# A change to a kernel

A Trainium2 kernel in raw Bass. Each change is traced through the code before it is run; then its result is given, and at the end why.

## The inputs

From the reference program:

~~~python
kernel_name = 'mk_sandwich_d1_jaxref_r8_8b7ca4'
~~~

The reference program's inputs, by name, type and shape:

~~~text
L0_attn_x: float32 [8, 512, 128]
L0_attn_w_qkv: float32 [192, 128]
L0_attn_w_proj: float32 [128, 128]
L0_attn_q_gain: float32 [16]
L0_ffn_centroids: float32 [8, 128]
L0_ffn_ln_g: float32 [8, 128]
L0_ffn_ln_b: float32 [8, 128]
L0_ffn_W1: float32 [8, 128, 512]
L0_ffn_b1: float32 [8, 512]
L0_ffn_W2: float32 [8, 512, 128]
L0_ffn_b2: float32 [8, 128]
~~~

## The kernel

This version passes the check below. Parts that the changes do not touch are left out, as marked.

~~~python
import concourse.bass as bass
from concourse import mybir
from contextlib import ExitStack
F32 = mybir.dt.float32
BF16 = mybir.dt.bfloat16
I32 = mybir.dt.int32
U32 = mybir.dt.uint32
ALU = mybir.AluOpType
ACT = mybir.ActivationFunctionType
AX = mybir.AxisListType
P = 128
BATCHES, SEQ, DIM = 8, 512, 128
HEADS, KV, HD = 16, 4, 8
REP = HEADS // KV
TB = SEQ // P
TILES = BATCHES * TB
QK = (HEADS + KV) * HD
QKV = QK + KV * HD
GROUP = 64
EXPERTS, FF = 8, 512
# ... lines 21 to 31 stand in the diff
ROW_X, ROW_U, ROW_R, ROW_ID, ROW = 0, DIM, 2 * DIM, 2 * DIM + 1, 2 * DIM + 2
TOKENS = BATCHES * SEQ
CAP = TOKENS + P
SORTED = TOKENS // P + EXPERTS - 1
STEP = 3
STEPS = SORTED // STEP
NO_TOKEN = 1 << 20
T_ID, T_TRI, T_COS, T_SIN = 0, 128, 256, 256 + TB * QK
# ... lines 40 to 42 left out
T_ALL = T_S + SORTED
# ... lines 44 to 46 left out
PRO, FIRST, LOOP, LAST, END = range(5)
# ... lines 48 to 54 left out
def base(per_phase, phase, i):
    done = sum(per_phase[p] * MIXED[p] for p in range(phase))
    return done + per_phase[phase] * (i - 1) if phase == LOOP else done
# ... lines 58 to 61 left out
HEADS_IN = {PRO: 0, FIRST: HEADS, LOOP: HEADS, LAST: HEADS, END: 0}
# ... lines 63 to 65 left out
PREP_IN = {PRO: 1, FIRST: 1, LOOP: 1, LAST: 0, END: 0}
# ... lines 67 to 77 left out
def sandwich(nc, x, w_qkv, w_proj, q_gain, centroids, ln_g, ln_b, W1, b1, W2, b2, tables, out):
    rows = nc.dram_tensor("rows_by_expert", [EXPERTS * CAP, ROW], F32).ap()
    out_rows = out.rearrange("b s d -> (b s) d")
    ctx = ExitStack()
    with ctx:
        def sb(name, shape, dt=F32):
            return ctx.enter_context(nc.sbuf_tensor(name, shape, dt))
        def sem(name):
            return ctx.enter_context(nc.semaphore(name))
        table = sb("table", [P, T_ALL])
# ... lines 88 to 90 left out
        ident_b = sb("ident_b", [P, P], BF16)
        tri_b = sb("tri_b", [P, P], BF16)
        ones_b = sb("ones_b", [P, P], BF16)
        x_all = sb("x_all", [P, TILES, DIM])
# ... lines 95 to 98 left out
        b2_all = sb("b2_all", [P, EXPERTS * DIM])
# ... lines 100 to 102 left out
        cent_t = sb("cent_t", [P, EXPERTS])
        rows8 = sb("rows8", [EXPERTS * FB, 4, P])
# ... lines 105 to 112 stand in the diff
        stats = sb("stats", [P, TILES, 6])
        x_mv = sb("x_mv", [P, TILES, 2])
        x_rstd = sb("x_rstd", [P, TILES])
        xn = sb("xn", [P, TB, DIM])
        xnt = sb("xnt", [P, SEQ])
        qk = sb("qk", [P, TB, QK])
# ... lines 119 to 124 stand in the diff
        kt = sb("kt", [KROWS, SEQ], BF16)
        yt = sb("yt", [P, SEQ])
        ya = sb("ya", [P, TB, HEADS, HD + 1])
# ... lines 128 to 154 left out
        w_scb = sb("w_scb", [64, NWB * 2], BF16)
        w_th = sb("w_th", [64, NWB * 2])
# ... lines 157 to 184 stand in the diff
        plan_ones = carve(EXPERTS)[0:1, :]
        plan_start = carve(EXPERTS)[0:1, :]
        plan_past = carve_plan(SORTED, EXPERTS + 1)
# ... lines 188 to 191 left out
        ps = ctx.enter_context(nc.psum_tensor("ps", [P, 4096], F32))
        BANK = 512
# ... lines 194 to 200 left out
        pool_set = sem("pool_set")
# ... lines 202 to 209 left out
        exp_done = sem("exp_done")
# ... lines 211 to 215 left out
        xn_ready = sem("xn_ready")
        x_var = sem("x_var")
# ... lines 218 to 225 stand in the diff
        ysq_ready = sem("ysq_ready")
        y_ms_ready = sem("y_ms_ready")
# ... lines 228 to 238 left out
        filled = sem("filled")
        block = ctx.enter_context(nc.Block())
# ... lines 241 to 246 stand in the diff
            with eng.Fori(0, LOOPS // 2) as pair:
                body(LOOP, 2 * pair + 1, 1)
                body(LOOP, 2 * pair + 2, 0)
            body(LAST, BATCHES - 1, 1)
            body(END, BATCHES, 0)
        srt_loaded = [sem(f"srt_loaded_{t}") for t in range(2 * STEP)]
        w1_moved = [sem(f"w1_moved_{t}") for t in range(2 * STEP)]
        sxn_ready = sem("sxn_ready")
# ... lines 255 to 259 left out
        ub_ready = sem("ub_ready")
        y_added = sem("y_added")
# ... lines 262 to 268 stand in the diff
        y_aggr_done = sem("y_aggr_done")
        y_normed = sem("y_normed")
        class Turn:
            def __init__(self, n, half, uses=None):
                self.n, self.half, self.at = n, half, half * STEP
                self.uses = n // 2 + 1 if uses is None else uses
            def later(self, by):
                return Turn(self.n + by, (self.half + by) % 2, self.uses + (self.half + by) // 2)
            def starts(self, n):
                return isinstance(self.n, int) and self.n < n
        def each_step(eng, body, ahead=0):
            for n in range(3):
                body(Turn(n, n % 2))
            with eng.Fori(0, (STEPS - 3) // 2 - ahead) as pair:
                body(Turn(2 * pair + 3, 1, pair + 2))
                body(Turn(2 * pair + 4, 0, pair + 3))
            for n in range(STEPS - 2 * ahead, STEPS):
                body(Turn(n, n % 2))
# ... lines 287 to 307 stand in the diff
            if k:
                return misc_value(phase, i, f"Y{YT_ORDER[phase][k - 1]}")
            return base(MISC, phase, i)
        @block.sync
        def _(sp):
# ... lines 313 to 316 left out
            sp.dma_start(w_raw3[:, 0:3, :], wq_v).then_inc(loaded_w, 16)
            sp.dma_start(w_raw3[:, 3:5, :], wp_v).then_inc(loaded_w, 16)
            sp.dma_start(x_all[:, 0:TB, :], x_v[:, 0:TB, :]).then_inc(loaded_x, 16)
            sp.dma_start(table[:], tables).then_inc(loaded_t, 16)
            sp.dma_start(x_all[:, TB:2 * TB, :], x_v[:, TB:2 * TB, :]).then_inc(loaded_t, 16)
            sp.dma_start(gain[:], q_gain.unsqueeze(0).to_broadcast([P, HEADS])).then_inc(loaded_t, 16)
            sp.dma_start(rows8[0:EXPERTS, 0, :], centroids).then_inc(loaded_t, 16)
            sp.dma_start(rows8[0:EXPERTS, 1, :], ln_g).then_inc(loaded_t, 16)
            sp.dma_start(rows8[0:EXPERTS, 2, :], ln_b).then_inc(loaded_t, 16)
            sp.dma_start(rows8[:, 3, :], b1.rearrange("e (f p) -> (e f) p", p=P)).then_inc(loaded_t, 16)
            sp.dma_start(x_all[:, 2 * TB:, :], x_v[:, 2 * TB:, :]).then_inc(loaded_moe, 16)
            sp.dma_start(w1[:].rearrange("p (e f) -> p e f", e=EXPERTS),
                         W1.rearrange("e d f -> d e f")).then_inc(loaded_moe, 16)
            sp.dma_start(w2[:].rearrange("p (e c d) -> p e c d", e=EXPERTS, c=FB),
# ... lines 331 to 337 stand in the diff
                           + sum(DRAINED_BY[s] == "dve" for s in ORDER[phase][:ORDER[phase].index("P4") + 1]))
                if phase == LOOP:
                    sp.wait_ge(scores_ready, base(HEADS_IN, phase, i))
                for n in range(len(Q_PART)):
                    sp.dma_start(q_op[HD * n:HD * n + HD, 1 - half, :, :], qt[:, Q_PART[n], :]
                                 ).then_inc(ops_loaded, 16)
                    sp.dma_start(k_op[HD * n:HD * n + HD, 1 - half, :, :],
                                 kt[32 * K_PART[n]:32 * K_PART[n] + 32, :]).then_inc(ops_loaded, 16)
            iterations(sp, move)
            sp.wait_ge(plan_ready, 1)
            for e in range(EXPERTS):
                first = sp.value_load(fill_i[0:1, e:e + 1], min_val=0, max_val=EXPERTS * CAP - P)
                sp.dma_start(rows[bass.ds(first, P), :], fill[:]).then_inc(filled, 16)
            sp.wait_ge(filled, 16 * EXPERTS)
# ... lines 352 to 388 stand in the diff
            def link(ins):
                done[0] += 1
                ins.then_inc(step_pool, 1)
# ... lines 392 to 400 stand in the diff
                           channel_multiplier=1).then_inc(pool_set, 1)
            nc.gpsimd.memset(fill[:, 0:ROW_ID], 0.0).then_inc(pool_set, 1)
            nc.gpsimd.memset(fill[:, ROW_ID:ROW].bitcast(I32), NO_TOKEN).then_inc(pool_set, 1)
            def rsqrt(out_ap, in_ap, scale, eps, n, signal):
                link(nc.gpsimd.tensor_scalar(out_ap, in_ap, scale, eps, ALU.mult, ALU.add))
                settle()
                exponent = minus_half[:, 0:n]
                if len(out_ap.shape) == 3:
                    exponent = exponent.rearrange("p (a b) -> p a b", a=out_ap.shape[1])
                nc.gpsimd.tensor_tensor(out_ap, out_ap, exponent, ALU.pow).then_inc(signal, 1)
            def body(phase, i, half):
                if phase == LOOP:
                    pool.sem_clear(step_pool)
                    done[0] = 0
                prep, post = PREP_IN[phase], POST_IN[phase]
                p_now = base(PREP_IN, phase, i) + 1
# ... lines 417 to 420 left out
                def mask(h):
                    n = base(HEADS_IN, phase, i) + h + 1
                    hold(pool, exp_done, n)
                    for first, step, blocks in DIAG:
                        a = probs[:, h % (2 * REP), first:first + P]
                        v = bass.AP(a.tensor, a.offset, [a.ap[0], [step, blocks], [1, P]])
                        nc.gpsimd.affine_select(out=v, in_=v, compare_op=ALU.is_ge, fill=0.0, base=0,
                                                pattern=[[0, blocks], [1, P]], channel_multiplier=-1
                                                ).then_inc(masked, 1)
# ... lines 430 to 437 stand in the diff
                    nc.gpsimd.tensor_tensor(ysq[:], yv, yv, ALU.mult).then_inc(ysq_ready, 1)
                def rms_y():
                    hold(pool, y_ms_ready, o_now)
# ... lines 441 to 453 left out
                def scatter():
                    hold(pool, slot_ready, o_now)
                    for t in range(TB):
                        nc.gpsimd.indirect_dma_start(
                            out=rows, out_offset=bass.IndirectOffsetOnAxis(ap=slot[:, t:t + 1], axis=0),
# ... lines 459 to 466 stand in the diff
                if phase == FIRST:
                    side[13] = [lambda: x_stats(2, 2 * TB, TILES)]
# ... lines 469 to 475 left out
        def sorted_act(act):
            act.wait_ge(plan_ready, 1)
            def body(s):
                ex = experts_of(act, s)
                for t in range(STEP):
                    act.wait_ge(h_ps_ready, s.n * STEP + t + 1)
                    if not s.starts(2):
                        act.wait_ge(y_ps_ready, (s.n - 2) * STEP + t + 1)
                    for f in range(FB):
                        o = (2 + t) * BANK + f * P
                        nc.scalar.activation(hid[:, s.at + t, f * P:(f + 1) * P], ps[:, o:o + P], ACT.Relu,
                                             bias=b1_t[:, bass.ds(ex[t] * FB + f, 1)]).then_inc(hid_ready, 1)
            each_step(act, body)
        @block.scalar
        def _(act):
            def body(phase, i, half):
                def copy_y(g):
                    n = base(YT_IN, phase, i) + YT_ORDER[phase].index(g) + 1
                    act.wait_ge(pv_done, n)
                    if not (isinstance(n, int) and n == 1):
                        act.wait_ge(misc_ready, prev_y(phase, i, g))
                    nc.scalar.copy(yt[:], y_ps).then_inc(yt_copied, 1)
                def exp(h):
                    n = base(HEADS_IN, phase, i) + h
                    act.wait_ge(scores_ready, n + 1)
                    if h % REP == 0 and not (phase == FIRST and h < 2 * REP):
                        act.wait_ge(pv_done, (i * KV + h // REP) - 1)
                    s0 = (h % 2) * 3 * BANK
                    nc.scalar.activation(probs[:, h % (2 * REP), :], ps[:, s0:s0 + SCORES], ACT.Exp
                                         ).then_inc(exp_done, 1)
                def drain(step, dst):
                    act.wait_ge(misc_ready, misc_value(phase, i, step))
                    nc.scalar.copy(dst, misc_ps).then_inc(drained["act"], 1)
                for h in range(HEADS):
                    if h % REP == 0:
                        g = (h // REP - 2) % KV
                        if g in YT_ORDER[phase]:
                            copy_y(g)
                    if HEADS_IN[phase]:
                        exp(h)
                    if h == 2 and PREP_IN[phase]:
                        drain("P0", xnt[:])
                    if h == 7 and POST_IN[phase]:
                        drain("O0", ynt[:])
                    if h == 12 and POST_IN[phase]:
                        drain("O2", xnt[:])
            iterations(act, body)
            sorted_act(act)
        def sorted_pe(pe):
            pe.wait_ge(plan_ready, 1)
            def turn(s):
                if not s.starts(2):
                    pe.wait_ge(sxt_ready, (s.n - 1) * STEP)
                for t in range(STEP):
                    pe.wait_ge(sxn_ready, s.n * STEP + t + 1)
                    o = s.half * BANK + t * P
                    nc.tensor.transpose(ps[:, o:o + P], sxn[:, s.at + t, :], ident).then_inc(sxt_ps_ready, 1)
            def body(s):
                ex = experts_of(pe, s)
                for t in range(STEP):
                    pe.wait_ge(sxt_ready, s.n * STEP + t + 1)
                    pe.wait_ge(w1_moved[s.at + t], 16 * s.uses)
                    if not s.starts(1):
                        pe.wait_ge(hid_ready, FB * ((s.n - 1) * STEP + t + 1))
                    for f in range(FB):
                        o = (2 + t) * BANK + f * P
# ... lines 542 to 548 stand in the diff
                    if t == 0 and not s.starts(2):
                        pe.wait_ge(y_added, (s.n - 1) * STEP)
                    o = (5 + s.half) * BANK + t * P
                    for f in range(FB):
                        last = nc.tensor.matmul(ps[:, o:o + P], hid[:, s.at + t, f * P:(f + 1) * P],
                                                w2[:, bass.ds((ex[t] * FB + f) * DIM, DIM)],
                                                start=(f == 0), stop=(f == FB - 1))
                    last.then_inc(y_ps_ready, 1)
# ... lines 557 to 559 left out
        def _(pe):
            pe.wait_ge(w_ready, 1)
            pe.wait_ge(loaded_t, 16 * 7)
            for a in range(NWB):
                nc.tensor.transpose(ps[:, a * 64:a * 64 + 64], w_f[:, a * P:(a + 1) * P], ident[0:64, 0:64])
            for a in range(3):
# ... lines 566 to 571 stand in the diff
                    if phase == PRO and k == 0:
                        return
                    e, v = drained_value(phase, i, k)
                    pe.wait_ge(drained[e], v)
                def scores(h):
                    n = base(HEADS_IN, phase, i) + h
                    if h == 0:
                        pe.wait_ge(ops_loaded, (i + 1) * 16 * 2 * len(Q_PART))
                    if not (phase == FIRST and h < 2):
                        pe.wait_ge(exp_done, n - 1)
                    for j in range(TB):
                        at0 = (h % 2) * 3 * BANK + SEG[j]
                        last = nc.tensor.matmul(ps[:, at0:at0 + SEQ - P * j],
# ... lines 585 to 587 left out
                    last.then_inc(scores_ready, 1)
                def values(g, j):
# ... lines 590 to 593 left out
                    if j == 0:
                        pe.wait_ge(masked, 2 * REP * (n + 1))
                        if not (isinstance(n, int) and n == 0):
                            pe.wait_ge(yt_copied, n)
                    for hh in range(REP):
                        h = gg * REP + hh
                        c = SEG[j]
                        last = nc.tensor.matmul(y_ps[32 * hh:32 * hh + 32, P * j:SEQ],
# ... lines 602 to 614 left out
                def p_step(k):
# ... lines 616 to 633 left out
                    else:
# ... lines 635 to 642 left out
                        if k == 4:
                            for t in range(TB):
                                o = (TB + t) * P
                                last = nc.tensor.transpose(mb[0:KROWS, o:o + P], k_parts[:, t, :, :].rearrange("p c k -> p (c k)"),
                                                           ident_b[:])
                    last.then_inc(misc_ready, 1)
                def o_step(k):
# ... lines 650 to 654 left out
                    if k == 0:
                        pe.wait_ge(yn_ready, n)
                        for t in range(TB):
                            last = nc.tensor.transpose(m[:, t * P:(t + 1) * P],
                                                       yn[:, t, :, :].rearrange("p h d -> p (h d)"), ident)
                    elif k == 1:
                        pe.wait_ge(drained["act"], acts + 1)
                        for t in range(TB):
                            last = nc.tensor.matmul(m[:, t * P:(t + 1) * P], ynt[:, t * P:(t + 1) * P],
                                                    wt_proj[:], start=True, stop=True)
                    elif k == 2:
                        pe.wait_ge(u_ready, n)
                        for t in range(TB):
                            last = nc.tensor.transpose(m[:, t * P:(t + 1) * P],
                                                       row_out[:, t, ROW_U:ROW_U + DIM], ident)
                    elif k == 3:
                        pe.wait_ge(drained["act"], acts + 2)
                        for t in range(TB):
                            last = nc.tensor.matmul(m[:, t * EXPERTS:(t + 1) * EXPERTS],
                                                    xnt[:, t * P:(t + 1) * P], cent_t[:], start=True, stop=True)
                    else:
                        pe.wait_ge(onehot_ready, n)
                        for t in range(TB + 1):
                            o = m[:, t * EXPERTS:(t + 1) * EXPERTS]
                            for b in range(t):
                                last = nc.tensor.matmul(o, ones_b[:], onehot[:, b, :], start=(b == 0),
                                                        stop=(b == TB - 1))
                            if t < TB:
                                last = nc.tensor.matmul(o, tri_b[:], onehot[:, t, :], start=(t == 0), stop=True)
                    last.then_inc(misc_ready, 1)
                at_head = {1: [(y_turn, 2)], 2: [(p_step, 0)], 3: [(p_step, 1)], 4: [(p_step, 2)],
                           5: [(y_turn, 3)], 7: [(o_step, 0)], 8: [(o_step, 1)], 9: [(y_turn, 0)],
# ... lines 687 to 692 stand in the diff
                    g = h // REP - 1
                    if (phase in (LOOP, LAST)) or (phase == FIRST and g >= 0) or (phase == END and g < 0):
# ... lines 695 to 702 left out
        def make_plan(dve, link, settle):
# ... lines 704 to 744 left out
            mine = plan_mine
# ... lines 746 to 752 left out
            V.tensor_copy(starts_i[:].unsqueeze(2), first).then_inc(plan_ready, 1)
        def sorted_dve(dve):
            V = nc.vector
            dve.wait_ge(plan_ready, 1)
            def normed(s):
                for t in range(STEP):
# ... lines 759 to 766 stand in the diff
                for t in range(STEP):
                    if not s.starts(2):
                        dve.wait_ge(h_ps_ready, (s.n - 2) * STEP + t + 1)
# ... lines 770 to 816 stand in the diff
            done = [0]
            def link(ins):
                done[0] += 1
                ins.then_inc(step_dve, 1)
            def settle():
                dve.wait_ge(step_dve, done[0])
# ... lines 823 to 856 left out
            dve.wait_ge(loaded_t, 16 * 7)
# ... lines 858 to 863 stand in the diff
            link(V.tensor_copy(wt_qkv[:, 0:P].rearrange("p (d h) -> p h d", h=HEADS),
                               ps[:, 0:P].rearrange("p (h d) -> p h d", h=HEADS)))
# ... lines 866 to 872 left out
            link(V.tensor_copy(b1_t[:], ps[:, BANK + 32:BANK + 64]))
            settle()
# ... lines 875 to 883 stand in the diff
                p_now = base(PREP_IN, phase, i) + 1
                o_now = base(POST_IN, phase, i) + 1
# ... lines 886 to 895 left out
                def norm_x():
# ... lines 897 to 902 left out
                    if phase != PRO:
                        dve.wait_ge(misc_ready, base(MISC, phase, i))
                    for t in range(TB):
                        tile = (i + 1) * TB + t
                        ins = V.tensor_scalar(xn[:, t, :].unsqueeze(1), x_all[:, bass.ds(tile, 1), :],
# ... lines 908 to 912 left out
                def drain_y(g):
                    ready(f"Y{g}")
                    src = misc_ps.rearrange("p (t h c) -> p t h c", t=TB, h=REP)[:, :, :, 0:HD + 1]
                    V.tensor_copy(ya[:, :, g * REP:(g + 1) * REP, :], src).then_inc(drained["dve"], 1)
# ... lines 917 to 925 left out
                def after_qkv():
                    settle()
                    dve.wait_ge(drained["dve"], base(BY["dve"], phase, i) + sum(
# ... lines 929 to 933 left out
                    for a, b, n in ((0, H, H), (H, 0, H), (P, P + K, K), (P + K, P, K)):
                        link(V.tensor_tensor(swp[:, :, a:a + n], qk[:, :, b:b + n], sin3[:, :, a:a + n], ALU.mult))
# ... lines 936 to 959 stand in the diff
                    link(V.tensor_copy(parts[:, 0], qk[:]))
# ... lines 961 to 969 left out
                def drain_parts(k):
                    step = f"P{k}"
                    ready(step)
                    if phase != PRO and k == 3:
                        dve.wait_ge(ops_loaded, (i + 1) * 16 * 2 * len(Q_PART))
# ... lines 975 to 978 left out
                    else:
                        link(V.tensor_copy(qt[:, 2, :], src[:, 0:SEQ]))
                        V.tensor_copy(kt[:], src[0:KROWS, SEQ:2 * SEQ]).then_inc(drained["dve"], 1)
# ... lines 982 to 993 left out
                def ln_stats(src, mv, signal):
# ... lines 995 to 997 left out
                    for t in range(TB):
                        ins = V.bn_aggr(mv[:, t, :], zstat[:, t, :])
# ... lines 1000 to 1052 left out
                def place():
# ... lines 1054 to 1058 left out
                    V.tensor_tensor(region[:], region[:], m[:, TB * EXPERTS:(TB + 1) * EXPERTS],
                                    ALU.add).then_inc(drained["dve"], 1)
# ... lines 1061 to 1067 left out
                    dve.wait_ge(drained["dve"], base(BY["dve"], phase, i) + BY["dve"][phase])
                    hold(dve, slot_ready, o_now)
                turns = [(norm_x, prep), (lambda: drain_y(2), phase >= LOOP),
# ... lines 1071 to 1073 left out
                         (drain_proj, post), (split_parts, prep), (lambda: drain_y(0), FIRST <= phase <= LAST),
                         (residual, post), (make_u, post),
# ... lines 1076 to 1081 stand in the diff
                if phase == FIRST:
                    dve.wait_ge(loaded_moe, 64)
# ... lines 1084 to 1126 left out
~~~

## The check

Each version is built for the chip and then run in the instruction-level simulator with its race detector on. The run must end, and the outputs must be finite and agree with the reference within bounds. A version can fail by a data race, a semaphore race, a deadlock, NaN or inf, wrong values, a read of memory that it has not written, or a refusal by the build. The simulator fills memory that was never written with NaN and refuses most reads of bytes that still belong to an earlier tile.

## Change 1, to the kernel above

~~~diff
--- before.py
+++ after.py
@@ -21,11 +21,14 @@
 FB = FF // P
 LN_EPS = 1e-5
 RMS_EPS = 1.1920928955078125e-07
+RSQRT_MAGIC = 0x5F3759DF
 SCALE_MIN = 1.0011717677116394e-08
 PARTS = 3
 Q_PART = [0, 1, 2, 0, 1, 0]
 K_PART = [0, 0, 0, 1, 1, 2]
+SHIFT_ROW = HD * len(Q_PART)
 KROWS = 96
+GAIN_BOUND = 8.0
 SCORES = 1280
 SEG = [0, 512, 1024, 896]
 DIAG = [(0, 512, 3), (896, 0, 1)]
@@ -105,8 +108,9 @@
         gain = sb("gain", [P, HEADS])
         wt_qkv = sb("wt_qkv", [P, QKV])
         wt_proj = sb("wt_proj", [P, DIM])
-        minus_half = sb("minus_half", [P, TB * (HEADS + KV)])
-        q_op = sb("q_op", [KROWS, 2, HEADS, SEQ], BF16)
+        minus_half = sb("minus_half", [P, TILES])
+        q_all = sb("q_all", [P, 2, HEADS, SEQ], BF16)
+        q_op = q_all[0:KROWS]
         k_op = sb("k_op", [KROWS, 2, KV, SEQ], BF16)
         v_op = sb("v_op", [P, 2, TB, KV, 32])
         probs = sb("probs", [P, 2 * REP, SCORES])
@@ -119,6 +123,13 @@
         sq = sb("sq", [P, TB, QK])
         swp = sb("swp", [P, TB, QK])
         ss = sb("ss", [P, TB, HEADS + KV])
+        rs = sb("rs", [P, TB, HEADS + KV])
+        rs_t = sb("rs_t", [P, TB, HEADS + KV])
+        big_f = sb("big_f", [1, 2])
+        big_i = sb("big_i", [1, 1], I32)
+        g_max = sb("g_max", [P, TB, HEADS])
+        g_parts = sb("g_parts", [P, TB, PARTS, HEADS], BF16)
+        g_turned = sb("g_turned", [PARTS * HEADS, SEQ], BF16)
         parts = sb("parts", [P, PARTS, TB, QK], BF16)
         k_parts = sb("k_parts", [P, TB, PARTS, KV * HD], BF16)
         qt = sb("qt", [P, PARTS, SEQ], BF16)
@@ -157,28 +168,31 @@
         experts_i = sb("experts_i", [1, SORTED], I32)
         starts_i = sb("starts_i", [1, SORTED], I32)
         w1_tile = sb("w1_tile", [P, 2 * STEP, FF])
-        ids = sb("ids", [P, STEP], I32)
+        ids = sb("ids", [P, 2 * STEP], I32)
         n_tok = sb("n_tok", [P, EXPERTS])
         n_int = sb("n_int", [1, EXPERTS], I32)
         fill_i = sb("fill_i", [1, EXPERTS], I32)
         n_tiles = sb("n_tiles", [1, EXPERTS])
         end_t = sb("end_t", [1, EXPERTS])
         fill = sb("fill", [P, ROW])
-        pflat = probs[:, :, :].rearrange("p a b -> p (a b)")
-        at = [0]
-        def carve(n):
-            at[0] += n
-            return pflat[:, at[0] - n:at[0]]
-        srt = carve(2 * STEP * ROW).rearrange("p (k c) -> p k c", c=ROW)
-        sxn = carve(2 * STEP * P).rearrange("p (k c) -> p k c", c=P)
-        sxt = carve(2 * STEP * P).rearrange("p (k c) -> p k c", c=P)
-        hid = carve(2 * STEP * FF).rearrange("p (k c) -> p k c", c=FF)
-        ub = carve(2 * STEP * P).rearrange("p (k c) -> p k c", c=P)
-        y_s = carve(STEP * P).rearrange("p (k c) -> p k c", c=P)
-        res = carve(2 * STEP * P).rearrange("p (k c) -> p k c", c=P)
-        y_stat = carve(STEP * 6).rearrange("p (k c) -> p k c", c=6)
-        y_mv = carve(STEP * 2).rearrange("p (k c) -> p k c", c=2)
-        y_rstd = carve(STEP)
+        free = [x_all[:].rearrange("p a b -> p (a b)"),
+                q_all[:].rearrange("p a h s -> p (a h s)").bitcast(F32)]
+        at = [0, 0]
+        def carve(n, where=1):
+            at[where] += n
+            return free[where][:, at[where] - n:at[where]]
+        def by_tile(n, width, where=1):
+            return carve(n * width, where).rearrange("p (k c) -> p k c", c=width)
+        srt = probs[:].rearrange("p a b -> p (a b)")[:, 0:SORTED * ROW].rearrange("p (k c) -> p k c", c=ROW)
+        hid = by_tile(2 * STEP, FF, 0)
+        sxn = by_tile(2 * STEP, P, 0)
+        sxt = by_tile(2 * STEP, P)
+        ub = by_tile(2 * STEP, P)
+        y_s = by_tile(2 * STEP, P)
+        res = by_tile(2 * STEP, P)
+        y_stat = by_tile(STEP, 6)
+        y_mv = by_tile(2 * STEP, 2)
+        y_rstd = carve(2 * STEP)
         def carve_plan(rows_n, n):
             a = carve(rows_n * n)[0:1, :]
             return a.rearrange("p (s e) -> p s e", e=n)
@@ -218,8 +232,14 @@
         x_rstd_ready = sem("x_rstd_ready")
         qk_copied = sem("qk_copied")
         qk_sq = sem("qk_sq")
-        qk_ss = sem("qk_ss")
-        qk_rstd = sem("qk_rstd")
+        gain_checked = sem("gain_checked")
+        guard_scores = sem("guard_scores")
+        guard_read = sem("guard_read")
+        guard_step = sem("guard_step")
+        guard_parts = sem("guard_parts")
+        guard_turned = sem("guard_turned")
+        guard_copied = sem("guard_copied")
+        guard_loaded = sem("guard_loaded")
         parts_ready = sem("parts_ready")
         ops_loaded = sem("ops_loaded")
         yn_ready = sem("yn_ready")
@@ -241,6 +261,9 @@
         def hold(eng, signal, value):
             eng.wait_ge(signal, value)
             eng.sem_inc(passed, 1)
+        def gain_is_big(eng):
+            eng.wait_ge(gain_checked, 1)
+            return eng.value_load(big_i[0:1, 0:1], min_val=0, max_val=1)
         def iterations(eng, body):
             body(PRO, -1, 1)
             body(FIRST, 0, 0)
@@ -262,7 +285,7 @@
         y_var = sem("y_var")
         y_rstd_ready = sem("y_rstd_ready")
         res_ready = sem("res_ready")
-        stored = sem("stored")
+        stored = [sem(f"stored_{h}") for h in range(2)]
         y_eps = sem("y_eps")
         ids_ready = sem("ids_ready")
         y_stats_done = sem("y_stats_done")
@@ -287,21 +310,30 @@
         def experts_of(eng, s):
             return [eng.value_load(experts_i[0:1, bass.ds(s.n * STEP + t, 1)], min_val=0, max_val=EXPERTS - 1)
                     for t in range(STEP)]
+        def is_last(s, n=1):
+            return isinstance(s.n, int) and s.n >= STEPS - n
         def sorted_loads(sp):
             def load(s):
-                ex = experts_of(sp, s)
                 for t in range(STEP):
                     start = sp.value_load(starts_i[0:1, bass.ds(s.n * STEP + t, 1)], min_val=0,
                                           max_val=EXPERTS * CAP - P)
                     if not s.starts(2):
-                        sp.wait_ge(stored, 16 * STEP * (s.n - 1))
-                    sp.dma_start(srt[:, s.at + t, :], rows[bass.ds(start, P), :]).then_inc(srt_loaded[s.at + t], 16)
+                        sp.wait_ge(srt_loaded[s.at + t], 16 * (s.uses - 1))
+                    sp.dma_start(srt[:, bass.ds(s.n * STEP + t, 1), :].rearrange("p a c -> p (a c)"),
+                                 rows[bass.ds(start, P), :]).then_inc(srt_loaded[s.at + t], 16)
+            def body(s):
+                if not is_last(s):
+                    load(s.later(1))
+                ex = experts_of(sp, s)
+                for t in range(STEP):
                     if not s.starts(2):
                         sp.wait_ge(h_ps_ready, (s.n - 2) * STEP + t + 1)
                     sp.dma_start(w1_tile[:, s.at + t, :], w1[:, bass.ds(ex[t] * FF, FF)]
                                  ).then_inc(w1_moved[s.at + t], 16)
-            each_step(sp, load)
-            sp.wait_ge(stored, 16 * SORTED)
+            load(Turn(0, 0))
+            each_step(sp, body, ahead=1)
+            for h in range(2):
+                sp.wait_ge(stored[h], 16 * STEP * ((STEPS + 1 - h) // 2))
         YT_ORDER = {PRO: [], FIRST: [0, 1], LOOP: [2, 3, 0, 1], LAST: [2, 3, 0, 1], END: [2, 3]}
         def prev_y(phase, i, g):
             k = YT_ORDER[phase].index(g)
@@ -331,7 +363,13 @@
                          W2.rearrange("e (c p) d -> p e c d", p=P)).then_inc(loaded_moe, 16)
             sp.dma_start(b2_all[:], b2.rearrange("e d -> (e d)").unsqueeze(0).to_broadcast([P, EXPERTS * DIM])
                          ).then_inc(loaded_moe, 16)
+            big = gain_is_big(sp)
             def move(phase, i, half):
+                if HEADS_IN[phase]:
+                    with sp.If(big == 1):
+                        hold(sp, guard_copied, i + 1)
+                        sp.dma_start(q_op[SHIFT_ROW:SHIFT_ROW + PARTS, half, :, :], g_turned[:]
+                                     ).then_inc(guard_loaded, 16)
                 if not PREP_IN[phase]:
                     return
                 sp.wait_ge(drained["dve"], base(BY["dve"], phase, i)
@@ -352,37 +390,46 @@
             sp.wait_ge(scattered, 16 * TILES)
             sorted_loads(sp)
         def sorted_pool(pool):
-            def body(s):
+            def add_bias(s):
                 ex = experts_of(pool, s)
                 for t in range(STEP):
                     hold(pool, srt_loaded[s.at + t], 16 * s.uses)
                     if not s.starts(2):
                         hold(pool, y_added, (s.n - 2) * STEP + t + 1)
-                    nc.gpsimd.tensor_tensor(ub[:, s.at + t, :], srt[:, s.at + t, ROW_U:ROW_U + DIM],
-                                            b2_all[:, bass.ds(ex[t] * DIM, DIM)], ALU.add).then_inc(ub_ready, 1)
-                if not s.starts(1):
-                    finish(s.later(-1))
-            def finish(s):
+                    nc.gpsimd.tensor_tensor(ub[:, s.at + t, :].unsqueeze(1),
+                                            srt[:, bass.ds(s.n * STEP + t, 1), ROW_U:ROW_U + DIM],
+                                            b2_all[:, bass.ds(ex[t] * DIM, DIM)].unsqueeze(1), ALU.add
+                                            ).then_inc(ub_ready, 1)
+            def rstd(s):
+                mine = y_rstd[:, s.at:s.at + STEP]
                 hold(pool, y_var, s.n + 1)
-                nc.gpsimd.tensor_scalar(y_rstd, y_mv[:, :, 1], 1.0, LN_EPS, ALU.mult, ALU.add
+                nc.gpsimd.tensor_scalar(mine, y_mv[:, s.at:s.at + STEP, 1], 1.0, LN_EPS, ALU.mult, ALU.add
                                         ).then_inc(y_eps, 1)
                 hold(pool, y_eps, s.n + 1)
-                nc.gpsimd.tensor_tensor(y_rstd, y_rstd, minus_half[:, 0:STEP], ALU.pow
-                                        ).then_inc(y_rstd_ready, 1)
-                if not s.starts(1):
-                    hold(pool, stored, 16 * STEP * s.n)
-                nc.gpsimd.tensor_copy(ids[:].unsqueeze(2), srt[:, s.at:s.at + STEP, ROW_ID:ROW].bitcast(I32)
+                nc.gpsimd.tensor_tensor(mine, mine, minus_half[:, 0:STEP], ALU.pow).then_inc(y_rstd_ready, 1)
+            def store(s):
+                if not s.starts(2):
+                    hold(pool, stored[s.half], 16 * STEP * (s.uses - 1))
+                nc.gpsimd.tensor_copy(ids[:, s.at:s.at + STEP].unsqueeze(2),
+                                      srt[:, bass.ds(s.n * STEP, STEP), ROW_ID:ROW].bitcast(I32)
                                       ).then_inc(ids_ready, 1)
                 hold(pool, ids_ready, s.n + 1)
                 for t in range(STEP):
                     hold(pool, res_ready, s.n * STEP + t + 1)
                     nc.gpsimd.indirect_dma_start(
-                        out=out_rows, out_offset=bass.IndirectOffsetOnAxis(ap=ids[:, t:t + 1], axis=0),
+                        out=out_rows, out_offset=bass.IndirectOffsetOnAxis(ap=ids[:, s.at + t:s.at + t + 1], axis=0),
                         in_=res[:, s.at + t, :], in_offset=None,
-                        bounds_check=TOKENS - 1, oob_is_err=False).then_inc(stored, 16)
+                        bounds_check=TOKENS - 1, oob_is_err=False).then_inc(stored[s.half], 16)
+            def body(s):
+                if not is_last(s):
+                    add_bias(s.later(1))
+                rstd(s)
+                if not s.starts(1):
+                    store(s.later(-1))
             pool.wait_ge(plan_ready, 1)
-            each_step(pool, body)
-            finish(Turn(STEPS - 1, (STEPS - 1) % 2))
+            add_bias(Turn(0, 0))
+            each_step(pool, body, ahead=1)
+            store(Turn(STEPS - 1, (STEPS - 1) % 2))
         @block.gpsimd
         def _(pool):
             done = [0]
@@ -392,9 +439,9 @@
             def settle():
                 pool.wait_ge(step_pool, done[0])
             nc.gpsimd.memset(minus_half[:], -0.5).then_inc(pool_set, 1)
-            nc.gpsimd.memset(k_op[:].rearrange("p a g s -> p (a g s)").bitcast(U32), 0).then_inc(pool_set, 1)
+            nc.gpsimd.memset(k_op[:].rearrange("p a g s -> p (a g s)"), 1.0).then_inc(pool_set, 1)
             nc.gpsimd.memset(v_op[:], 0.0).then_inc(pool_set, 1)
-            nc.gpsimd.memset(q_op[:].rearrange("p a g s -> p (a g s)").bitcast(U32), 0).then_inc(pool_set, 1)
+            nc.gpsimd.memset(q_op.rearrange("p a g s -> p (a g s)").bitcast(U32), 0).then_inc(pool_set, 1)
             pool.wait_ge(pool_set, 4)
             nc.gpsimd.memset(v_op[:, :, :, :, HD:HD + 1], 1.0).then_inc(pool_set, 1)
             nc.gpsimd.iota(tok_all[:], pattern=[[P, TILES]], base=0,
@@ -430,8 +477,6 @@
                 def square_qk():
                     hold(pool, qk_copied, p_now)
                     nc.gpsimd.tensor_tensor(sq[:], qk[:], qk[:], ALU.mult).then_inc(qk_sq, 1)
-                    hold(pool, qk_ss, p_now)
-                    rsqrt(ss[:], ss[:], 1.0 / HD, RMS_EPS, TB * (HEADS + KV), qk_rstd)
                 def square_y():
                     hold(pool, yn_ready, o_now)
                     yv = yn[:].rearrange("p t h d -> p t (h d)")
@@ -459,8 +504,6 @@
                             in_=row_out[:, t, :], in_offset=None).then_inc(scattered, 16)
                 if phase == PRO:
                     x_stats(1, 0, 2 * TB)
-                if phase == FIRST:
-                    todo = {0: [lambda: None]}
                 heads = range(HEADS) if HEADS_IN[phase] else []
                 side = {4: [square_qk] * prep, 7: [square_y] * post, 8: [rms_y] * post, 9: [rstd_z] * post,
                         11: [rstd_x2] * post, 15: [scatter] * post}
@@ -542,7 +585,7 @@
                         last = nc.tensor.matmul(ps[:, o:o + P], w1_tile[:, s.at + t, f * P:(f + 1) * P],
                                                 sxt[:, s.at + t, :], start=True, stop=True)
                     last.then_inc(h_ps_ready, 1)
-                if not (isinstance(s.n, int) and s.n == STEPS - 1):
+                if not is_last(s):
                     turn(s.later(1))
                 for t in range(STEP):
                     pe.wait_ge(hid_ready, FB * (s.n * STEP + t + 1))
@@ -566,6 +609,28 @@
                 nc.tensor.transpose(ps[:, BANK + a * 8:BANK + a * 8 + 8], rows8[0:EXPERTS, a, :],
                                     ident[0:EXPERTS, 0:EXPERTS])
             nc.tensor.transpose(ps[:, BANK + 32:BANK + 64], rows8[:, 3, :], ident[0:32, 0:32]).then_inc(wt_ready, 1)
+            big = gain_is_big(pe)
+            BLOCKS = REP * TB
+            def guard(phase, i, half):
+                hold(pe, ops_loaded, (i + 1) * 16 * 2 * len(Q_PART))
+                if phase != FIRST:
+                    hold(pe, exp_done, base(HEADS_IN, phase, i))
+                with pe.Fori(0, KV) as g:
+                    for r in range(REP):
+                        for t in range(TB):
+                            hold(pe, guard_read, (i * KV + g) * BLOCKS + r * TB + t + 1)
+                            q_block = q_op[0:SHIFT_ROW, half, bass.ds(g * REP + r, 1), t * P:(t + 1) * P]
+                            keys = k_op[0:SHIFT_ROW, half, bass.ds(g, 1), 0:P * (t + 1)]
+                            nc.tensor.matmul(ps[:, t * BANK:t * BANK + P * (t + 1)],
+                                             q_block.rearrange("p a s -> p (a s)"),
+                                             keys.rearrange("p a s -> p (a s)"),
+                                             start=True, stop=True).then_inc(guard_scores, 1)
+                hold(pe, guard_parts, i + 1)
+                for t in range(TB):
+                    last = nc.tensor.transpose(ps.bitcast(BF16)[0:PARTS * HEADS, t * P:(t + 1) * P],
+                                               g_parts[:, t, :, :].rearrange("p c h -> p (c h)"), ident_b[:])
+                last.then_inc(guard_turned, 1)
+                hold(pe, guard_loaded, 16 * (i + 1))
             def body(phase, i, half):
                 def open_bank(step):
                     k = ORDER[phase].index(step)
@@ -687,6 +752,9 @@
                            10: [(p_step, 3)], 11: [(p_step, 4)], 12: [(o_step, 2)], 13: [(y_turn, 1)],
                            14: [(o_step, 3)], 15: [(o_step, 4)]}
                 segs = {1: [0], 2: [1], 3: [2, 3]}
+                if HEADS_IN[phase]:
+                    with pe.If(big == 1):
+                        guard(phase, i, half)
                 for h in range(HEADS):
                     if HEADS_IN[phase]:
                         scores(h)
@@ -759,8 +827,9 @@
                     dve.wait_ge(srt_loaded[s.at + t], 16 * s.uses)
                     if not s.starts(2):
                         dve.wait_ge(sxt_ps_ready, (s.n - 2) * STEP + t + 1)
-                    V.tensor_scalar(sxn[:, s.at + t, :], srt[:, s.at + t, ROW_U:ROW_U + DIM],
-                                    srt[:, s.at + t, ROW_R:ROW_R + 1], None, ALU.mult).then_inc(sxn_ready, 1)
+                    tile = bass.ds(s.n * STEP + t, 1)
+                    V.tensor_scalar(sxn[:, s.at + t, :].unsqueeze(1), srt[:, tile, ROW_U:ROW_U + DIM],
+                                    srt[:, tile, ROW_R], None, ALU.mult).then_inc(sxn_ready, 1)
             def affine(s):
                 ex = experts_of(dve, s)
                 dve.wait_ge(sxt_ps_ready, (s.n + 1) * STEP)
@@ -770,47 +839,49 @@
                     o = s.half * BANK + t * P
                     V.tensor_scalar(sxt[:, s.at + t, :], ps[:, o:o + P], g_t[:, bass.ds(ex[t], 1)],
                                     bb_t[:, bass.ds(ex[t], 1)], ALU.mult, ALU.add).then_inc(sxt_ready, 1)
-            def finish(s):
+            def sums(s):
                 dve.wait_ge(y_ps_ready, (s.n + 1) * STEP)
+                if not s.starts(2):
+                    dve.wait_ge(res_ready, (s.n - 1) * STEP)
                 for t in range(STEP):
                     dve.wait_ge(ub_ready, s.n * STEP + t + 1)
                     o = (5 + s.half) * BANK + t * P
-                    V.tensor_tensor(y_s[:, t, :], ps[:, o:o + P], ub[:, s.at + t, :], ALU.add
+                    V.tensor_tensor(y_s[:, s.at + t, :], ps[:, o:o + P], ub[:, s.at + t, :], ALU.add
                                     ).then_inc(y_added, 1)
                 for t in range(STEP):
                     dve.wait_ge(y_added, s.n * STEP + t + 1)
-                    V.bn_stats(y_stat[:, t, :], y_s[:, t, :]).then_inc(y_stats_done, 1)
+                    V.bn_stats(y_stat[:, t, :], y_s[:, s.at + t, :]).then_inc(y_stats_done, 1)
                 hold(dve, y_stats_done, (s.n + 1) * STEP)
-                if not s.starts(1):
-                    hold(dve, y_rstd_ready, s.n)
-                for t in range(STEP):
-                    ins = V.bn_aggr(y_mv[:, t, :], y_stat[:, t, :])
+                for t in range(STEP):
+                    ins = V.bn_aggr(y_mv[:, s.at + t, :], y_stat[:, t, :])
                     if t < STEP - 1:
                         ins.then_inc(y_aggr_done, 1)
                 ins.then_inc(y_var, 1)
-                dve.wait_ge(y_var, s.n + 1)
+            def results(s):
                 dve.wait_ge(y_rstd_ready, s.n + 1)
                 for t in range(STEP):
-                    V.tensor_scalar(y_s[:, t, :], y_s[:, t, :], y_mv[:, t, 0:1], y_rstd[:, t:t + 1],
-                                    ALU.subtract, ALU.mult).then_inc(y_normed, 1)
+                    V.tensor_scalar(y_s[:, s.at + t, :], y_s[:, s.at + t, :], y_mv[:, s.at + t, 0:1],
+                                    y_rstd[:, s.at + t:s.at + t + 1], ALU.subtract, ALU.mult).then_inc(y_normed, 1)
                 for t in range(STEP):
                     dve.wait_ge(y_normed, s.n * STEP + t + 1)
                     if not s.starts(2):
-                        dve.wait_ge(stored, 16 * STEP * (s.n - 1))
-                    V.tensor_tensor(res[:, s.at + t, :], y_s[:, t, :], srt[:, s.at + t, 0:DIM], ALU.add
-                                    ).then_inc(res_ready, 1)
-                dve.wait_ge(res_ready, (s.n + 1) * STEP)
+                        dve.wait_ge(stored[s.half], 16 * STEP * (s.uses - 1))
+                    V.tensor_tensor(res[:, s.at + t, :].unsqueeze(1), y_s[:, s.at + t, :].unsqueeze(1),
+                                    srt[:, bass.ds(s.n * STEP + t, 1), 0:DIM], ALU.add).then_inc(res_ready, 1)
             def body(s):
-                last = s.n if isinstance(s.n, int) else 0
-                if last < STEPS - 1:
+                if not is_last(s):
                     affine(s.later(1))
-                finish(s)
-                if last < STEPS - 2:
+                if not is_last(s, 2):
                     normed(s.later(2))
+                sums(s)
+                if not s.starts(1):
+                    results(s.later(-1))
+                dve.wait_ge(y_var, s.n + 1)
             normed(Turn(0, 0))
             affine(Turn(0, 0))
             normed(Turn(1, 1))
             each_step(dve, body, ahead=1)
+            results(Turn(STEPS - 1, (STEPS - 1) % 2))
         @block.vector
         def _(dve):
             V = nc.vector
@@ -858,6 +929,16 @@
             link(V.tensor_copy(ident_b[:], ident))
             link(V.tensor_copy(tri_b[:], table[:, T_TRI:T_TRI + P]))
             link(V.memset(ones_b[:], 1.0))
+            link(V.tensor_scalar(rs_t[0:1, 0, 0:HEADS], gain[0:1, :], -1.0, None, ALU.mult))
+            settle()
+            link(V.tensor_tensor(rs_t[0:1, 0, 0:HEADS], rs_t[0:1, 0, 0:HEADS], gain[0:1, :], ALU.max))
+            settle()
+            link(V.tensor_reduce(big_f[:, 0:1], rs_t[0:1, 0, 0:HEADS], AX.X, ALU.max))
+            settle()
+            link(V.tensor_scalar(big_f[:, 1:2], big_f[:, 0:1], GAIN_BOUND, None, ALU.is_gt))
+            settle()
+            V.tensor_copy(big_i[:], big_f[:, 1:2]).then_inc(gain_checked, 1)
+            dve.sem_inc(guard_read, TB)
             link(V.tensor_scalar(gain[:], gain[:], float(HD) ** -0.5, None, ALU.mult))
             link(V.tensor_copy(region[:], table[:, T_BASE:T_BASE + EXPERTS]))
             dve.wait_ge(wt_ready, 1)
@@ -875,9 +956,41 @@
             V.memset(stats[:, 0, 0:1], 0.0).then_inc(wt_copied, 1)
             dve.wait_ge(wt_copied, 1)
             dve.wait_ge(pool_set, 8)
+            big = gain_is_big(dve)
+            def guard(phase, i, half):
+                steps = [0]
+                def then(ins):
+                    steps[0] += 1
+                    ins.then_inc(guard_step, 1)
+                    hold(dve, guard_step, steps[0])
+                with dve.Fori(0, KV) as g:
+                    dve.sem_clear(guard_step)
+                    steps[0] = 0
+                    for r in range(REP):
+                        for t in range(TB):
+                            hold(dve, guard_scores, (i * KV + g) * REP * TB + r * TB + t + 1)
+                            diagonal = ps[:, t * BANK + t * P:t * BANK + t * P + P]
+                            then(V.scalar_tensor_tensor(diagonal, table[:, T_TRI:T_TRI + P], -3.0e38, diagonal,
+                                                        ALU.mult, ALU.add))
+                            V.tensor_reduce(g_max[:, t, bass.ds(g * REP + r, 1)],
+                                            ps[:, t * BANK:t * BANK + P * (t + 1)], AX.X, ALU.max
+                                            ).then_inc(guard_read, 1)
+                hold(dve, guard_read, TB + (i + 1) * HEADS * TB)
+                dve.sem_clear(guard_step)
+                steps[0] = 0
+                then(V.tensor_scalar(g_max[:], g_max[:], -1.0, None, ALU.mult))
+                then(V.tensor_copy(g_parts[:, :, 0, :], g_max[:]))
+                then(V.tensor_tensor(g_max[:], g_max[:], g_parts[:, :, 0, :], ALU.subtract))
+                then(V.tensor_copy(g_parts[:, :, 1, :], g_max[:]))
+                V.tensor_tensor(g_parts[:, :, 2, :], g_max[:], g_parts[:, :, 1, :], ALU.subtract
+                                ).then_inc(guard_parts, 1)
+                hold(dve, guard_turned, i + 1)
+                if phase != FIRST:
+                    hold(dve, guard_loaded, 16 * i)
+                V.tensor_copy(g_turned[:], ps.bitcast(BF16)[0:PARTS * HEADS, 0:SEQ]).then_inc(guard_copied, 1)
+                hold(dve, guard_copied, i + 1)
             def body(phase, i, half):
                 if phase == LOOP:
-                    settle_here = None
                     dve.sem_clear(step_dve)
                     done[0] = 0
                 prep, post = PREP_IN[phase], POST_IN[phase]
@@ -936,24 +1049,38 @@
                     dve.wait_ge(qk_sq, p_now)
                     link(V.tensor_reduce(ss[:, :, 0:HEADS], sq[:, :, 0:P].rearrange("p t (d h) -> p t h d", h=HEADS),
                                          AX.X, ALU.add))
-                    V.tensor_reduce(ss[:, :, HEADS:], sq[:, :, P:QK].rearrange("p t (d g) -> p t g d", g=KV),
-                                    AX.X, ALU.add).then_inc(qk_ss, 1)
+                    link(V.tensor_reduce(ss[:, :, HEADS:], sq[:, :, P:QK].rearrange("p t (d g) -> p t g d", g=KV),
+                                         AX.X, ALU.add))
                     settle()
                     link(V.tensor_tensor(qk[:], qk[:], cos.rearrange("p (t c) -> p t c", t=TB), ALU.mult))
                     settle()
+                    link(V.tensor_scalar(ss[:], ss[:], 1.0 / HD, RMS_EPS, ALU.mult, ALU.add))
                     link(V.tensor_tensor(qk[:], qk[:], swp[:], ALU.add))
+                    settle()
+                    link(V.tensor_scalar(rs[:].bitcast(I32), ss[:].bitcast(I32), 1, None,
+                                         ALU.logical_shift_right))
+                    settle()
+                    link(V.tensor_scalar(rs[:].bitcast(I32), rs[:].bitcast(I32), -1, RSQRT_MAGIC,
+                                         ALU.mult, ALU.add))
+                    for _ in range(3):
+                        settle()
+                        link(V.scalar_tensor_tensor(rs_t[:], rs[:], -0.5, ss[:], ALU.mult, ALU.mult))
+                        settle()
+                        link(V.tensor_tensor(rs_t[:], rs_t[:], rs[:], ALU.mult))
+                        settle()
+                        link(V.scalar_tensor_tensor(rs[:], rs_t[:], 1.5, rs[:], ALU.add, ALU.mult))
+                    settle()
+                    link(V.tensor_tensor(rs[:, :, 0:HEADS], rs[:, :, 0:HEADS],
+                                         gain[:].unsqueeze(1).to_broadcast([P, TB, HEADS]), ALU.mult))
                 def split_parts():
-                    dve.wait_ge(qk_rstd, p_now)
-                    link(V.tensor_tensor(ss[:, :, 0:HEADS], ss[:, :, 0:HEADS],
-                                         gain[:].unsqueeze(1).to_broadcast([P, TB, HEADS]), ALU.mult))
                     settle()
                     for t in range(TB):
                         link(V.tensor_tensor(qk[:, t, 0:P].rearrange("p (d h) -> p d h", h=HEADS),
                                              qk[:, t, 0:P].rearrange("p (d h) -> p d h", h=HEADS),
-                                             ss[:, t, 0:HEADS].unsqueeze(1).to_broadcast([P, HD, HEADS]), ALU.mult))
+                                             rs[:, t, 0:HEADS].unsqueeze(1).to_broadcast([P, HD, HEADS]), ALU.mult))
                         link(V.tensor_tensor(qk[:, t, P:QK].rearrange("p (d g) -> p d g", g=KV),
                                              qk[:, t, P:QK].rearrange("p (d g) -> p d g", g=KV),
-                                             ss[:, t, HEADS:].unsqueeze(1).to_broadcast([P, HD, KV]), ALU.mult))
+                                             rs[:, t, HEADS:].unsqueeze(1).to_broadcast([P, HD, KV]), ALU.mult))
                     settle()
                     if phase != PRO:
                         dve.wait_ge(misc_ready, base(MISC, phase, i))
@@ -1076,6 +1203,9 @@
                          (lambda: drain_parts(3), prep), (lambda: drain_parts(4), prep),
                          (lambda: drain_y(1), FIRST <= phase <= LAST),
                          (choose, post), (place, post)]
+                if HEADS_IN[phase]:
+                    with dve.If(big == 1):
+                        guard(phase, i, half)
                 for f, on in turns:
                     if on:
                         f()
~~~

### Trace

1. Hunks in order.
- Constants: `RSQRT_MAGIC`, `SHIFT_ROW` = 48, `GAIN_BOUND`.
- `minus_half` becomes 32 wide. `q_all` has 128 rows and `q_op` is its first 96.
- New tiles: `rs`, `rs_t`, `big_*`, `g_*`. `ids` becomes 6 wide.
- Scratch is re-carved: `srt` in `probs`, `hid`/`sxn` in `x_all`, the rest in `q_all`.
- Semaphores: `qk_ss`/`qk_rstd` go; guard semaphores and `stored[2]` come.
- SP: loads run one turn ahead, plus a guarded DMA. Pool: split into `add_bias`, `rstd`, `store`. `k_op` is set to 1.0.
- PE: guard, `is_last`. DVE: gain test, guard, Newton rsqrt, `sums`/`results`.

2. Scratch sizes. REP = 4, so `probs` has 8*1280 = 10240 floats. `srt` needs 39*258 = 10062, which fits. `x_all` has 32*128 = 4096; `hid` 3072 + `sxn` 768 = 3840. `q_all` is 2*16*512 bf16 = 8192 floats. The four tiles of 768 make 3072, the stats 18+12+6, the visible plan parts 8+8+351, giving 3475. The hidden plan carves have about 4700 floats left.

3. SBUF growth: `rs` and `rs_t` 640 B, `g_max` 256, `g_parts` 384, `g_turned` 1024, a few more, minus 192 for `minus_half`; about 2.1 KB. A total cannot be formed from the printed lines. `q_all` costs nothing per partition, since 96 rows already reserved all partitions.

4. Does anything still use the aliased memory? Plan scratch lies in `q_all`, last read by scores in LAST. DVE reaches `make_plan` after END's `place`, which needs `o_step(4)`; PE matmuls complete in program order, as the Trainium skill's tensor engine page states, so LAST scores are finished. `srt` over `probs`: END's PV matmuls precede that same `o_step`. SP waits `plan_ready`, `filled` and `scattered`. `x_all` is read by the residual, `norm_x` and the stats on DVE, all before END's place; ACT writes `hid` only after `plan_ready`. Closed.

5. `k_op` = 1.0: rows 0..47 are overwritten by DMA, rows 48..95 stay 1. `q_op` rows 48..95 stay 0 unless the guard runs. The extra products are 1*0, so scores are unchanged. The memset is a plain bf16 one, and the number of `pool_set` increments is the same.

6. `minus_half` at 32 columns: is any `rsqrt` wider? The 80-wide call is removed. `x_stats(2, 2*TB, TILES)` covers 24. The y norm's width is in omitted lines; per-token sums would need 4, while per-head sums would need 64. Not visible, so no fault is claimed.

7. Newton step. `ss` becomes mean + eps after a `settle()`. Shift by 1 on an int32 view is a raw-bit operation. The next instruction computes -x + magic with fp32 arithmetic: values near 5e8 and 1.6e9 are rounded to units of at most 128, which alters the seed by about 1e-5. Three iterations: 3.4e-2 to 1.7e-3 to 5e-6 to rounding. Formula: `rs_t` = -0.5*rs*ss, times rs, then (+1.5)*rs. Correct, with a settle before each dependent read. `split_parts` settles before reading `rs`.

8. Waits removed with `qk_ss`/`qk_rstd`. `sq` rewritten by Pool next iteration: it holds `qk_copied`, issued by DVE after its reduces were settled. `qk` read by Pool against DVE's cos multiply: `dve.wait_ge(qk_sq, p_now)` stands first. `ss` is now DVE only. `todo` was set only in FIRST, so it cannot have been used elsewhere unconditionally.

9. Gain test. `gain` is loaded (`loaded_t` 112). -g, max(-g, g), reduce, compare, copy, with a settle between each. `gain_checked` goes to 1 before SP, PE and DVE load `big_i`. The later scaling of `gain` follows settled reads. SP has already issued its loads when it waits, so no cycle. The If body runs only for |gain| > 8; it must still build.

10. Guard, if taken. `guard_read` starts at 4; block b reuses bank b%4 and waits b+1, i.e. block b-4 has been read. Shapes: g_turned [48,512] into q_op [3,16,512], the order (c h), like the existing k DMA. PE waits `ops_loaded`, which the previous move supplies; SP takes `guard_copied` before its next moves. DVE waits `guard_turned`. `guard_step` clears follow a wait for the last step. Transposes are bf16 in and out, 1 KiB in bank 0. The `rearrange` merges a size-1 axis with a slice; plausible, not shown elsewhere.

11. `Turn` arithmetic. later(1) from half 1 gives uses+1; later(-1) from half 0 gives -1//2 = -1, right for n-1 odd. `each_step(ahead=1)`: n = 0,1,2; four pairs 3..10; then 11, 12. SP, Pool and DVE each cover 13 turns.

12. SP. load(n+1) waits `srt_loaded` at 16*(uses-1), so at most one DMA is in flight per semaphore. Each tile has its own `srt` place, so no WAR. w1 of turn n waits h(n-2). load(n+2) sits behind w1(n) and w1(n+1) has not yet been required: the load for DVE's `normed(n+2)` in body n therefore needs only h(n-2). No cycle.

13. DVE body n. affine(n+1) needs transposes n+1, which PE body n issues before y(n). sums(n) writes `y_s[half]` after `res_ready >= 3(n-1)`, the end of results(n-2). For n=2: 3, from results(0) in body 1. `y_stat` is single: bn_stats(n) follows `wait_ge(y_var, n)`. `y_mv` and `y_rstd` are halved, and results(n-2) read both before `res_ready`. Last trips: body 11 does affine(12), no normed; body 12 sums(12), results(11); then results(12).

14. Pool body n: add_bias(n+1) needs y_added of n-1; rstd(n) needs y_var n+1; store(n-1) needs results(n-1), which DVE issues after sums(n). results(n-1) needs rstd(n-1) and stored(n-3), both in Pool bodies up to n-2 or n-1. At n=3, results(2) waits stored[0] >= 48 and store(0) was issued in Pool body 1. No cycle.

15. `stored[h]`: three DMAs share a semaphore, but waits use full multiples of 48, and the next group on that half is issued only after such a wait. The DMA page warns of partial counts from overlapping DMAs; with full totals that does not arise. Final waits: 48*7 and 48*6, matching 7 even and 6 odd turns. `ids` is protected by the same wait.

16. Operands. `srt[:, tile, ROW_R]` is [P,1] at a register offset, like `g_t[:, bass.ds(...)]`. `ids` source [P,3,1] matches. Output banks are unchanged: transposes 0/1, h 2..4, y 5/6; PE's y waits y_added 3(n-1).

17. Weighing. The riskiest new access is `y_s`/`res` reuse across the split `sums`/`results`, closed by `dve.wait_ge(res_ready, (s.n - 1) * STEP)` and the per-half `stored` wait. What remains is unseen: SBUF total, the width of the y rsqrt, and building the guard. No printed line fails, so the forecast is a pass.

Verdict before the run: it passes the check (chance of passing: 77 in 100).

### Result

The version passed the check.

## Why change 1 passed

A near version failed with a semaphore race:

~~~text
SemaphoreRace: DVE (I-10415) waits for semaphore $174 stored >= 48, which can be met by Pool (I-1830) (incremented it to 16), Pool (I-1835) (incremented it to 32), Pool (I-1840) (incremented it to 48) and also by Pool (I-1914) (incremented it to 64), Pool (I-1919) (incremented it to 80), Pool (I-1924) (incremented it to 96): on hardware the wait may pass after either.
~~~

From that version to this one:

~~~diff
--- before.py
+++ after.py
@@ -286,5 +286,5 @@
         y_rstd_ready = sem("y_rstd_ready")
         res_ready = sem("res_ready")
-        stored = sem("stored")
+        stored = [sem(f"stored_{h}") for h in range(2)]
         y_eps = sem("y_eps")
         ids_ready = sem("ids_ready")
@@ -333,5 +333,6 @@
             load(Turn(0, 0))
             each_step(sp, body, ahead=1)
-            sp.wait_ge(stored, 16 * SORTED)
+            for h in range(2):
+                sp.wait_ge(stored[h], 16 * STEP * ((STEPS + 1 - h) // 2))
         YT_ORDER = {PRO: [], FIRST: [0, 1], LOOP: [2, 3, 0, 1], LAST: [2, 3, 0, 1], END: [2, 3]}
         def prev_y(phase, i, g):
@@ -409,5 +410,5 @@
             def store(s):
                 if not s.starts(2):
-                    hold(pool, stored, 16 * STEP * (s.n - 1))
+                    hold(pool, stored[s.half], 16 * STEP * (s.uses - 1))
                 nc.gpsimd.tensor_copy(ids[:, s.at:s.at + STEP].unsqueeze(2),
                                       srt[:, bass.ds(s.n * STEP, STEP), ROW_ID:ROW].bitcast(I32)
@@ -419,5 +420,5 @@
                         out=out_rows, out_offset=bass.IndirectOffsetOnAxis(ap=ids[:, s.at + t:s.at + t + 1], axis=0),
                         in_=res[:, s.at + t, :], in_offset=None,
-                        bounds_check=TOKENS - 1, oob_is_err=False).then_inc(stored, 16)
+                        bounds_check=TOKENS - 1, oob_is_err=False).then_inc(stored[s.half], 16)
             def body(s):
                 if not is_last(s):
@@ -865,5 +866,5 @@
                     dve.wait_ge(y_normed, s.n * STEP + t + 1)
                     if not s.starts(2):
-                        dve.wait_ge(stored, 16 * STEP * (s.n - 1))
+                        dve.wait_ge(stored[s.half], 16 * STEP * (s.uses - 1))
                     V.tensor_tensor(res[:, s.at + t, :].unsqueeze(1), y_s[:, s.at + t, :].unsqueeze(1),
                                     srt[:, bass.ds(s.n * STEP + t, 1), 0:DIM], ALU.add).then_inc(res_ready, 1)
~~~

The easiest place to break was the scatter of finished rows. Pool's `store(1)` has no wait for `store(0)`, because `if not s.starts(2)` skips the hold, so six indirect DMAs can be in flight. DVE's `results(2)` must know that `store(0)` has left `res` half 0.

With one `stored`, that wait is `16 * STEP * (s.n - 1)` = 48. The message names this wait: Pool I-1830, I-1835 and I-1840 (likely `store(0)`) bring the count to 48, and I-1914, I-1919 and I-1924 (likely `store(1)`) to 96. Increments of `store(1)` could fill the count while a `store(0)` DMA still reads `res`.

Here `.then_inc(stored[s.half], 16)` sends them to separate semaphores. On one half, `store(2)` issues only after `hold(pool, stored[s.half], 16 * STEP * (s.uses - 1))`, again 48, so only `store(0)` can meet the DVE wait for 48. The final SP waits ask for 336 and 288, which are seven even and six odd turns of 48.

The deciding rule is in the message, and the Trainium skill's DMA page agrees: two DMAs in flight on one semaphore can satisfy a wait before the earlier one has landed. The guard's `If` body runs only for a gain magnitude above 8; this result does not show whether it ran. A run on a chip was not run.

The trace in hindsight. The forecast was right. Step 15 decided it: full multiples of 48, and "the next group on that half is issued only after such a wait". Step 14 supplies the order that lets `results(2)` proceed. It did not spell out that a shared count would mix turns 0 and 1.

The pass settles the doubts about SBUF space, the builder accepting the guard, and the width of `minus_half`, which steps 3, 6 and 10 left on omitted lines or plausibility. Step 8's remark on `todo` also leaned on omitted lines.

To carry over. When a pipeline lets two turns of DMAs be outstanding, check for each wait that every increment it does not count is ordered after the wait or after the increments it counts; with a semaphore per buffer half, this holds if the next group on that half is issued only after the previous group's full count.
